# A change to a kernel

A Trainium2 kernel in raw Bass. Each change is traced through the code before it is run; then its result is given, and at the end why.

## The kernel

This version passes the check below. Parts that the changes do not touch are left out, as marked.

~~~python
from contextlib import ExitStack
import numpy as np
import concourse.bass as bass
from concourse import mybir
ALU = mybir.AluOpType
ACT = mybir.ActivationFunctionType
F32 = mybir.dt.float32
F32R = mybir.dt.float32r
AX = mybir.AxisListType
P = 128
B, C, H, W = 8, 64, 32, 32
HALVES = 2
IMAGES = B // HALVES
PIX = H * W
N = IMAGES * PIX
TILES = N // P
BANK = 512
# ... lines 18 to 25 left out
CHUNK = 256
CHUNKS = N // CHUNK
SLOTS = HALVES * CHUNK // P
LOW_GATES = 32
GATE_ROWS = LOW_GATES + 16
LOWEST = -3.0e38
LN_TILES = 4
def spread(ap, axis, count):
    shape = list(ap.shape)
    shape.insert(axis, count)
    return ap.unsqueeze(axis).broadcast_to(shape)
def layer_norm(k, turn, eps, loads, router=None):
    nc, x, xn = k.nc, k.x, k.xn
    WIDE = LN_TILES * P
    STEPS = N // WIDE
    ROWS = LN_TILES * HALVES
    t = turn * STEPS
    s, g = k.ln, k.gt
    with ExitStack() as ctx:
        def sb(name, shape):
            return ctx.enter_context(nc.sbuf_tensor(f"ln{turn}_{name}", shape, F32))
        def ps(name, shape):
            return ctx.enter_context(nc.psum_tensor(f"ln{turn}_{name}", shape, F32))
# ... lines 49 to 54 left out
        if router:
            top_two, w = router
            raw = ps("raw", [P, TILES, HALVES * top_two.experts])
# ... lines 58 to 65 left out
        def cols(i):
            return slice(i * WIDE, (i + 1) * WIDE)
        def staggered(*stages):
            for n in range(STEPS + len(stages) - 1):
                for behind, stage in enumerate(stages):
                    if 0 <= n - behind < STEPS:
                        stage(n - behind)
        @block.tensor
        def _(pe):
# ... lines 75 to 99 left out
            def route(i):
                if i == 0:
                    pe.wait_ge(w.loaded, w.all)
# ... lines 103 to 108 left out
            staggered(means, variances, scales, *([route] if router else []))
# ... lines 110 to 112 left out
        def _(act):
            def squares(i):
                act.wait_ge(s.mean, t + i + 1)
                act.copy(xn[:, cols(i)], mean[:, i % 2, :]).then_inc(s.centred, 1)
# ... lines 117 to 119 left out
            def deviations(i):
                act.wait_ge(s.var, t + i + 1)
                if i >= 2:
                    act.wait_ge(s.scale, t + i - 1)
                act.activation(dev[:, i % 2, :], var[:, i % 2, 0:P], ACT.Sqrt,
                               bias=k.eps[eps][0:ROWS]).then_inc(s.dev, 1)
            def highs(i):
                act.wait_ge(s.normed, t + i + 1)
# ... lines 128 to 135 stand in the diff
        def _(dve):
            def scales(i):
                dve.wait_ge(s.dev, t + i + 1)
                if i >= 2:
                    dve.wait_ge(s.wide, t + i - 1)
                dve.reciprocal(scale[:, i % 2, :], dev[:, i % 2, :]).then_inc(s.scale, 1)
            def norm(i):
# ... lines 143 to 146 left out
            def lows(i):
                for h in range(HALVES):
                    half, other = slice(h * C, (h + 1) * C), slice((1 - h) * C, (2 - h) * C)
                    dve.wait_ge(g.high, (k.mixtures * STEPS + i) * HALVES + h + 1)
                    dve.tensor_tensor(k.parts[other, h, cols(i)], xn[half, cols(i)],
                                      k.parts[half, h, cols(i)].bitcast(F32), ALU.subtract)
            if router:
                staggered(scales, norm, lows)
                dve.wait_ge(g.logits, (k.mixtures + 1) * STEPS)
                dve.tensor_tensor(top_two.logits[:],
                                  raw[:].rearrange("p t (h e) -> p (t h) e", e=top_two.experts),
                                  spread(w.router_bias[:], 1, HALVES * TILES), ALU.add)
            else:
                staggered(scales, norm)
        if router:
            @block.gpsimd
# ... lines 163 to 190 stand in the diff
        def sb(name, *shape):
            return ctx.enter_context(k.nc.sbuf_tensor(f"gt{k.mixtures}_{name}", [P, *shape], F32))
        E, T = m.experts, HALVES * TILES
        self.k, self.experts = k, E
        self.logits = sb("logits", T, E)
        self.gate = k.gate[:, 0:T * E].rearrange("p (t e) -> p t e", e=E)
        self.equal, self.rank = sb("equal", T, E), sb("rank", T, E)
# ... lines 198 to 200 left out
        self.step = k.mixtures * self.PARTS * self.STEPS
    def turn(self, part):
        return self.k.mixtures * self.PARTS + part + 1
    def tiles(self, part):
        start, end = ((0,) + self.TILES)[part:part + 2]
        return slice(start, end), end - start
# ... lines 207 to 210 left out
    def find(self, dve, part, i):
        own, T = self.tiles(part)
        E, logits, best, equal = self.experts, self.logits[:, own, :], self.best[i][:, 0:T], self.equal[:, 0:T, :]
        self.done(dve, dve.tensor_reduce(best, logits, AX.X, ALU.max))
        self.done(dve, dve.tensor_tensor(equal, logits, spread(best, 2, E), ALU.is_equal))
        self.done(dve, dve.tensor_tensor(self.rank[:, 0:T, :], equal, spread(self.k.countdown[:, 0:E], 1, T),
                                         ALU.mult))
    def mark(self, dve, part, i):
        own, T = self.tiles(part)
        logits, hot, rank, place = self.logits[:, own, :], self.one_hot[i][:, 0:T, :], self.rank[:, 0:T, :], self.place[:, 0:T]
        self.done(dve, dve.tensor_reduce(place, rank, AX.X, ALU.max))
        self.done(dve, dve.tensor_tensor(hot, rank, spread(place, 2, self.experts), ALU.is_equal))
        if i == 0:
            self.done(dve, dve.scalar_tensor_tensor(out=logits, in0=hot, scalar=LOWEST, in1=logits,
                                                    op0=ALU.mult, op1=ALU.add))
        else:
            dve.tensor_tensor(self.small[:, 0, 0:T], self.best[1][:, 0:T], self.best[0][:, 0:T],
                              ALU.subtract).then_inc(self.k.gt.gap, 1)
    def exponential(self, act, part):
        act.wait_ge(self.k.gt.gap, self.turn(part))
        T = self.tiles(part)[1]
        act.activation(self.small[:, 1, 0:T], self.small[:, 0, 0:T], ACT.Exp).then_inc(self.k.gt.exp, 1)
    def share(self, dve, part):
        T = self.tiles(part)[1]
        exp, second, total = (self.small[:, i, 0:T] for i in (1, 2, 3))
        dve.wait_ge(self.k.gt.exp, self.turn(part))
        self.done(dve, dve.tensor_scalar(second, exp, 1.0, None, ALU.add))
        self.done(dve, dve.reciprocal(total, second))
        self.done(dve, dve.tensor_tensor(second, exp, total, ALU.mult))
        self.done(dve, dve.tensor_tensor(self.equal[:, 0:T, :], self.one_hot[0][:, 0:T, :],
                                         spread(total, 2, self.experts), ALU.mult))
    def gates(self, dve, part):
        own, T = self.tiles(part)
        self.done(dve, dve.tensor_tensor(self.rank[:, 0:T, :], self.one_hot[1][:, 0:T, :],
                                         spread(self.small[:, 2, 0:T], 2, self.experts), ALU.mult))
        self.done(dve, dve.tensor_tensor(self.gate[:, own, :], self.equal[:, 0:T, :], self.rank[:, 0:T, :], ALU.add))
def mixture(k, turn, m, w, swiglu, top_two, last_layer):
    nc, x = k.nc, k.x
    E = m.experts
    COLS = HALVES * CHUNK
    F = m.hidden // P
    RING = 4
    LAG = 3
    ACTS = 1 if swiglu else F
    PACE = 2 * E // 7
    REST = slice(COLS // 2, COLS)
    split = ((0, slice(0, COLS)),) if swiglu else ((0, slice(0, REST.start)), (1, slice(0, COLS)))
    s = k.mx
    eb, rb, hb, gb, cb, db = (k.mx_base[n] for n in ("expert", "gelu", "swiglu", "tile", "step", "picked"))
    with ExitStack() as ctx:
        def sb(name, shape, dt=F32):
            return ctx.enter_context(nc.sbuf_tensor(f"mx{turn}_{name}", shape, dt))
        def ps(name, shape):
            return ctx.enter_context(nc.psum_tensor(f"mx{turn}_{name}", shape, F32))
# ... lines 265 to 271 stand in the diff
        turned = ps("turned", [E, COLS])
        block = ctx.enter_context(nc.Block())
        def loop(eng, step):
            step(0, 0, None)
            step(1, 1, 0)
            with eng.Fori(1, CHUNKS // 2, 1) as pair:
                step(2 * pair, 0, 2 * pair - 1)
                step(2 * pair + 1, 1, 2 * pair)
        def follows(n, count):
            return not (isinstance(n, int) and n < count)
        @block.tensor
        def _(pe):
            def first_layer(i, e):
                n = i * E + e
                tokens = k.parts[:, :, bass.ds(i * CHUNK, CHUNK)]
                for f in range(2):
                    if follows(n, 2):
                        if swiglu and f == 1:
                            pe.wait_ge(s.hidden, hb + n - 1)
                        else:
                            pe.wait_ge(s.act, gb + (n - 2) * ACTS + f + 1)
                    place = slice((e * 2 + f) * P, (e * 2 + f + 1) * P)
                    pe.matmul(first[:, e % 2, f, :], w.high[:, place], tokens, start=True, stop=False)
                    pe.matmul(first[:, e % 2, f, :], w.low[:, place], tokens,
                              start=False, stop=True).then_inc(s.first, 1)
# ... lines 297 to 308 stand in the diff
                pe.wait_ge(s.low, eb + n + 1)
                if not swiglu:
                    pe.wait_ge(s.low_rest, rb + n + 1)
                if e == 0 and follows(i, 2):
                    pe.wait_ge(s.added, cb + i - 1)
                for f in range(F):
                    for part in (high, low):
                        last = pe.matmul(out[:, bank, :], w.second_parts[:, e * F + f, :],
                                         part[:, e % RING, f, :], start=(e == 0 and f == 0 and part is high),
                                         stop=(e == E - 1 and f == F - 1 and part is low))
                last.then_inc(s.second, 1)
# ... lines 320 to 326 stand in the diff
                                        own_gates[:, q, :], k.identity[:])
                last.then_inc(s.gates_turned, 1)
            def step(i, bank, before):
                for e in range(E):
                    first_layer(i, e)
                    spread_gates(i, e, bank)
                    if e >= LAG:
# ... lines 334 to 340 stand in the diff
            for e in range(E - LAG, E):
                second_layer(CHUNKS - 1, e, 1)
        @block.scalar
        def _(act):
            def activate(i, e):
                n = i * E + e
                for f in range(ACTS):
                    act.wait_ge(s.first, 2 * eb + 2 * n + f + 1)
                    if follows(n, RING) and f == 0:
                        act.wait_ge(s.low, eb + n - RING + 1)
                        if not swiglu:
                            act.wait_ge(s.low_rest, rb + n - RING + 1)
                    if swiglu:
                        ins = act.activation(hidden[:, e % RING, f, :], first[:, e % 2, f, :], ACT.Silu)
                    else:
                        ins = act.activation(hidden[:, e % RING, f, :], first[:, e % 2, f, :], ACT.Gelu,
                                             bias=w.bias1[:, e * F + f:e * F + f + 1])
                    ins.then_inc(s.act, 1)
            def split_high(i, e):
                n = i * E + e
                for f, cols in split:
                    if swiglu:
                        act.wait_ge(s.hidden, hb + n + 1)
                    else:
                        act.wait_ge(s.gated, gb + n * F + f + 1)
# ... lines 366 to 376 stand in the diff
                    activate(i, e)
                    if e > 0:
# ... lines 379 to 385 stand in the diff
        def _(dve):
            def multiply(i, e):
                n = i * E + e
                dve.wait_ge(s.spread, eb + n + 1)
                for f in range(F):
                    own = hidden[:, e % RING, f, :]
                    dve.wait_ge(s.act, gb + n * ACTS + f + 1)
                    dve.tensor_tensor(own, spread_gate[:], own, ALU.mult).then_inc(s.gated, 1)
                if swiglu:
                    dve.wait_ge(s.first, 2 * eb + 2 * n + 2)
                    dve.wait_ge(s.gated, gb + n + 1)
                    dve.tensor_tensor(own, first[:, e % 2, 1, :], own, ALU.mult).then_inc(s.hidden, 1)
            def split_rest(i, e):
# ... lines 399 to 401 left out
                if follows(n, RING):
                    dve.wait_ge(s.second, eb + n - RING + 1)
                dve.tensor_copy(high[:, e % RING, 0, REST], own).then_inc(s.high_rest, 1)
                dve.wait_ge(s.high_rest, rb + n + 1)
                dve.tensor_tensor(low[:, e % RING, 0, REST], own, high[:, e % RING, 0, REST].bitcast(F32),
                                  ALU.subtract).then_inc(s.low_rest, 1)
            def pick_gates(i):
                if follows(i, 1):
                    dve.wait_ge(s.gates_turned, db + i)
# ... lines 411 to 419 stand in the diff
                            dve.wait_ge(s.added_high, HALVES * (cb + i) + h + 1)
                        ins = dve.tensor_tensor(place, place, out[part * C:(part + 1) * C, bank,
# ... lines 422 to 428 stand in the diff
                if n == 2 * PACE:
                    top_two.mark(dve, 1, 0)
                if n == 3 * PACE:
                    top_two.find(dve, 1, 1)
                if n == 4 * PACE:
                    top_two.mark(dve, 1, 1)
                if n == 5 * PACE:
                    top_two.share(dve, 1)
# ... lines 437 to 453 stand in the diff
            dve.memset(k.gate[:, HALVES * TILES * E:(HALVES * TILES + SLOTS) * E], 0.0)
            for i in range(2):
                top_two.find(dve, 0, i)
                top_two.mark(dve, 0, i)
# ... lines 458 to 465 stand in the diff
                n = i * E + e
                for f, cols in split:
                    pool.wait_ge(s.high, gb + n * F + f + 1)
                    last = pool.tensor_tensor(low[:, e % RING, f, cols], hidden[:, e % RING, f, cols],
                                              high[:, e % RING, f, cols].bitcast(F32), ALU.subtract)
                last.then_inc(s.low, 1)
            def step(i, bank, before):
# ... lines 473 to 475 left out
        if last_layer:
            @block.sync
            def _(sp):
                for j in range(IMAGES):
                    sp.wait_ge(s.added, cb + (j + 1) * PIX // CHUNK)
                    store_image(k, sp, j)
                sp.wait_ge(k.stored, 16 * HALVES * IMAGES)
    k.mx_base["expert"] += E * CHUNKS
    k.mx_base["gelu"] += 0 if swiglu else E * CHUNKS
    k.mx_base["swiglu"] += E * CHUNKS if swiglu else 0
    k.mx_base["tile"] += E * CHUNKS * F
    k.mx_base["step"] += CHUNKS
    k.mx_base["picked"] += CHUNKS + 1
def conv0(k, layer, turn):
# ... lines 490 to 492 left out
    GROUPS = TILES // GROUP
    with ExitStack() as ctx:
        def sb(name, shape):
            return ctx.enter_context(nc.sbuf_tensor("c0_" + name, shape, F32))
# ... lines 497 to 505 left out
        qv = sb("qv", [P, TILES, 2 * P])
        key_t = sb("key_t", [P, TILES, P])
        query = sb("query", [P, N])
        key_max, key_sum, key_scale = sb("key_max", [P, IMAGES]), sb("key_sum", [P, IMAGES]), sb("key_scale", [P, IMAGES])
        q_max, q_sum = sb("q_max", [P, TILES, QUADS]), sb("q_sum", [P, TILES, QUADS])
# ... lines 511 to 515 left out
        ps = ctx.enter_context(nc.psum_tensor("c0_ps", [P, 8, BANK], F32))
# ... lines 517 to 521 left out
        def _(pe):
# ... lines 523 to 535 left out
            for g in range(2 * GROUPS):
# ... lines 537 to 540 left out
                if g >= 2:
                    pe.wait_ge(s.turned, g - 1)
# ... lines 543 to 547 left out
                if g == GROUPS + 1:
                    pe.wait_ge(s.turned, GROUPS)
# ... lines 550 to 579 left out
            pe.wait_ge(s.turned, 2 * GROUPS)
            for c in range(N // BANK):
                if c >= 2:
                    pe.wait_ge(s.added, c - 1)
# ... lines 584 to 586 left out
        def _(act):
# ... lines 588 to 599 left out
            for g in range(2 * GROUPS):
# ... lines 601 to 603 left out
                act.copy(to, ps[:, 6 + g % 2, :]).then_inc(s.turned, 1)
# ... lines 605 to 607 left out
        def _(dve):
# ... lines 609 to 618 left out
            for g in range(GROUPS):
                dve.wait_ge(s.qv_ps, g + 1)
                b = 2 + 2 * (g % 2)
                dve.tensor_tensor(qv[:, g * GROUP:(g + 1) * GROUP, :],
                                  ps[:, b:b + 2, :].rearrange("p b (t c) -> p (b t) c", t=2),
                                  spread(bqv[:], 1, GROUP), ALU.add).then_inc(s.qv, 1)
            for r in range(4):
                dve.wait_ge(s.qv, 2 * (r + 1))
                done(dve.tensor_reduce(q_max[:, r * 8:(r + 1) * 8, :], q_quarter(r), AX.X, ALU.max))
                dve.tensor_tensor(q_quarter(r), q_quarter(r), spread(q_max[:, r * 8:(r + 1) * 8, :], 3, HK),
                                  ALU.subtract).then_inc(s.q_shift, 1)
# ... lines 630 to 643 left out
            dve.tensor_reduce(rows[:], context[:], AX.X, ALU.add).then_inc(s.small, 1)
# ... lines 645 to 669 left out
            dve.tensor_copy(gate_row[:].rearrange("p (t c) -> p t c", c=HK),
                            spread(tiny[:, 1, 0:16], 2, HK)).then_inc(s.small, 1)
# ... lines 672 to 675 left out
            dve.tensor_scalar(context_t[:].rearrange("p j c -> p (j c)"), ps[0:HK, 2, :], b_se[0:HK], None,
                              ALU.add).then_inc(s.small, 1)
# ... lines 678 to 683 left out
            for c in range(N // BANK):
                dve.wait_ge(s.out_ps, c + 1)
                place = x[:, c * BANK:(c + 1) * BANK]
                dve.scalar_tensor_tensor(out=place, in0=ps[:, 6 + c % 2, :], scalar=b_rep, in1=place,
                                         op0=ALU.add, op1=ALU.add).then_inc(s.added, 1)
    return turn + 1
def batch_norm(k, halves, gamma, beta):
    nc, xn, s = k.nc, k.xn, k.bn
    with ExitStack() as ctx:
# ... lines 693 to 695 left out
        ps = ctx.enter_context(nc.psum_tensor("bn_ps", [P, 2], F32))
# ... lines 697 to 708 left out
        def _(dve):
# ... lines 710 to 720 left out
            dve.scalar_tensor_tensor(out=own[:, 1:2], in0=own[:, 2:3], scalar=own[:, 2:3], in1=own[:, 3:4],
                                     op0=ALU.mult, op1=ALU.add).then_inc(s.own, 1)
            dve.wait_ge(s.both, 1)
            done(dve.tensor_copy(both[:, 0:2], ps[:]))
            dve.scalar_tensor_tensor(out=both[:, 2:3], in0=both[:, 0:1], scalar=both[:, 0:1], in1=both[:, 1:2],
                                     op0=ALU.mult, op1=ALU.subtract).then_inc(s.neg_var, 1)
# ... lines 727 to 732 left out
def conv1(k, layer, turn):
# ... lines 734 to 737 left out
    PAD = W + 2
# ... lines 739 to 741 left out
    with ExitStack() as ctx:
        def sb(name, shape):
            return ctx.enter_context(nc.sbuf_tensor("c1_" + name, shape, F32))
# ... lines 745 to 756 left out
        ps = ctx.enter_context(nc.psum_tensor("c1_ps", [P, RING, BANK], F32))
# ... lines 758 to 767 left out
        def _(act):
            act.wait_ge(s.cleared, 1)
            for j in range(IMAGES):
                act.copy(padded[:, j, 1:1 + H, 1:1 + W], image[:, j]).then_inc(s.padded, 1)
# ... lines 772 to 777 left out
        def _(pe):
# ... lines 779 to 784 left out
            for c in range(2 * IMAGES):
# ... lines 786 to 788 left out
                if c >= RING:
                    pe.wait_ge(s.added, c - RING + 1)
# ... lines 791 to 796 left out
        def _(dve):
# ... lines 798 to 805 left out
            dve.tensor_reduce(total[:], cells[:].rearrange("p (j c) -> p j c", c=CELLS), AX.X,
                              ALU.add).then_inc(s.total, 1)
# ... lines 808 to 830 left out
            for c in range(2 * IMAGES):
                dve.wait_ge(s.out_ps, c + 1)
                place = x[:, c * BANK:(c + 1) * BANK]
                dve.tensor_tensor(place, place, ps[:, c % RING, :], ALU.add).then_inc(s.added, 1)
    return turn + 1
def conv2(k, layer, turn):
    nc, x, xn, s = k.nc, k.x, k.xn, k.c2
    K, TAPS, A, ATAPS = 5, 25, 3, 9
    PAD = W + 4
    Q = HALVES * CM
    HALF = H // 2
    with ExitStack() as ctx:
        def sb(name, shape):
            return ctx.enter_context(nc.sbuf_tensor("c2_" + name, shape, F32))
# ... lines 845 to 859 left out
        def _(pe):
# ... lines 861 to 872 left out
            for c in range(2 * IMAGES):
                j, y = c // 2, (c % 2) * HALF
                q = slice(j * Q, (j + 1) * Q)
                if c >= 2:
                    pe.wait_ge(s.added, c - 1)
# ... lines 878 to 905 left out
        def _(pool):
# ... lines 907 to 909 left out
            for t in range(1, ATAPS):
                pool.wait_ge(s.product, t + 1)
                pool.wait_ge(s.far, t)
                pool.tensor_tensor(far[:], far[:], product[:, t % 2], ALU.add).then_inc(s.far, 1)
        @block.vector
        def _(dve):
# ... lines 916 to 920 left out
            dve.tensor_reduce(total[:], xn[:].rearrange("p (j n) -> p j n", n=PIX), AX.X,
                              ALU.add).then_inc(s.total, 1)
# ... lines 923 to 942 left out
            for c in range(2 * IMAGES):
                dve.wait_ge(s.out_ps, c + 1)
                place = x[:, c * BANK:(c + 1) * BANK]
                dve.scalar_tensor_tensor(out=place, in0=out_ps[:, c % 2, :], scalar=fuse_b, in1=place,
                                         op0=ALU.add, op1=ALU.add).then_inc(s.added, 1)
# ... lines 948 to 950 left out
QTILES = PIX // P
REACH = 2
XTILES = QTILES + 1
TAP_GROUP = 3
def conv3(k, layer, turn):
    nc, x, xn, s = k.nc, k.x, k.xn, k.c3
    GN = 2
    PAD = W + 2
    HALF = H // 2
    with ExitStack() as ctx:
        def sb(name, shape, dt=F32):
            return ctx.enter_context(nc.sbuf_tensor("c3_" + name, shape, dt))
# ... lines 963 to 991 left out
def offsets(k, PAD, HALF, w_off, off_b, coords, flag):
# ... lines 993 to 996 left out
    with ExitStack() as ctx:
        high, low = (ctx.enter_context(nc.sbuf_tensor(f"c3_padded_{n}", [P, IMAGES, PAD, PAD], F32R))
# ... lines 999 to 1003 left out
        ps = ctx.enter_context(nc.psum_tensor("c3_off_ps", [P, 2, BANK], F32))
        turned = ctx.enter_context(nc.psum_tensor("c3_turned", [P, 4, BANK], F32))
# ... lines 1006 to 1011 left out
        def _(pool):
            pool.memset(w_parts[:, :, ROWS:LOW_ROW].bitcast(F32), 0.0).then_inc(s.filled, 1)
            for j in range(IMAGES):
                for part in (high, low):
                    pool.memset(part[:, j].bitcast(F32), 0.0).then_inc(s.cleared, 1)
        @block.scalar
        def _(act):
            act.wait_ge(k.fetched_sem, k.fetched)
            act.copy(w_parts[:, :, 0:ROWS], w_off[:]).then_inc(s.w_high, 1)
            for j in range(IMAGES):
                act.wait_ge(s.cleared, 2 * j + 2)
                act.copy(inner(high, j), image(j)).then_inc(s.high, 1)
# ... lines 1024 to 1028 left out
        def _(pe):
# ... lines 1030 to 1041 left out
            for t in range(TILES):
# ... lines 1043 to 1045 left out
                if t % PER_BANK == PER_BANK - 1:
                    last.then_inc(s.turned, 1)
# ... lines 1048 to 1050 left out
        def _(dve):
# ... lines 1052 to 1057 left out
            dve.wait_ge(s.w_high, 1)
            dve.tensor_tensor(w_parts[:, :, LOW_ROW:LOW_ROW + ROWS], w_off[:], w_parts[:, :, 0:ROWS].bitcast(F32),
                              ALU.subtract).then_inc(s.w_low, 1)
            for j in range(IMAGES):
                dve.wait_ge(s.high, j + 1)
                dve.tensor_tensor(inner(low, j), image(j), inner(high, j).bitcast(F32),
                                  ALU.subtract).then_inc(s.padded, 1)
            for c in range(N // BANK):
                dve.wait_ge(s.off_high, c + 1)
                own = off[:, c * BANK:(c + 1) * BANK]
                dve.tensor_tensor(own, own, ps[LOW_ROW:LOW_ROW + ROWS, c % 2, :], ALU.add).then_inc(s.off, 1)
            dve.wait_ge(s.turned, TILES // PER_BANK)
# ... lines 1070 to 1082 left out
def sample(k, name, s, blocks, w_deform, coords, base, ints, sums, flag):
    nc, xn = k.nc, k.xn
    items = [(ty, h, q0, q1) for ty in range(QTILES) for h in range(HALVES) for q0, q1 in blocks[ty]]
    first = [i == 0 or items[i - 1][:2] != it[:2] for i, it in enumerate(items)]
    last_of = [i + 1 == len(items) or items[i + 1][:2] != it[:2] for i, it in enumerate(items)]
    G = TAPS // TAP_GROUP
    ITEMS, STEPS, SUMS, VALUES = len(items), len(items) * G, HALVES * QTILES, XTILES * G
    VCOLS = TAP_GROUP * C
    RMAX = max(q1 - q0 + 1 for _, _, q0, q1 in items) * TILE_ROWS
    EDGE = REACH + 1
    assert ITEMS % 2 == 0 and STEPS % 2 == 0
    with ExitStack() as ctx:
        def sb(nm, shape, dt=F32):
            return ctx.enter_context(nc.sbuf_tensor(f"c3_{name}_{nm}", shape, dt))
# ... lines 1097 to 1101 left out
        weights = sb("weights", [P, 2, TAP_GROUP, RMAX * W])
        matrix = sb("matrix", [P, 2, TAP_GROUP, RMAX * W])
        turned = ctx.enter_context(nc.psum_tensor(f"c3_{name}_turned", [P, 2, TAP_GROUP, BANK], F32))
# ... lines 1105 to 1117 left out
        def _(pe):
# ... lines 1119 to 1127 left out
            def turn(j, n):
                q0, q1 = items[n // G][2:]
                pe.wait_ge(s.weights, 1 + j * STEPS + n + 1)
                pe.wait_ge(s.matrix, 1 + j * STEPS + max(n - 1, 0))
# ... lines 1132 to 1135 left out
                last.then_inc(s.turned, 1)
            def multiply(j, n):
                i, g = n // G, n % G
                ty, h, q0, q1 = items[i]
                pe.wait_ge(s.matrix, 1 + j * STEPS + n + 1)
# ... lines 1141 to 1160 left out
        def _(act):
            def body(j):
                act.wait_ge(s.used, 1 + j * STEPS)
                for v in range(VALUES):
                    q, g = v // G, v % G
                    act.wait_ge(s.values_ps, 1 + j * VALUES + v + 1)
                    act.copy(values[:, q, g, :], sum_ps[:, v % 2, 0:HALVES * VCOLS]).then_inc(s.values, 1)
                for n in range(STEPS):
                    q0, q1 = items[n // G][2:]
                    width = (q1 - q0 + 1) * P
                    act.wait_ge(s.turned, 1 + j * STEPS + n + 1)
                    act.wait_ge(s.used, 1 + j * STEPS + max(n - 1, 0))
                    act.copy(matrix[:, n % 2, :, 0:width], turned[:, n % 2, :, 0:width]).then_inc(s.matrix, 1)
            run(act, body)
        @block.gpsimd
        def _(pool):
            def body(j):
                pool.wait_ge(s.position, 1 + j + 1)
                for i, (ty, h, q0, q1) in enumerate(items):
# ... lines 1180 to 1185 left out
                    pool.tensor_tensor(dist[:, i % 2, :, W:W + rows], spread(own[:, :, 0], 2, rows),
                                       spread(ints[:, start:start + rows], 1, TAPS),
                                       ALU.subtract).then_inc(s.dist, 1)
            run(pool, body)
        @block.vector
        def _(dve):
            def body(j):
# ... lines 1193 to 1195 left out
                def negate(i):
                    dve.wait_ge(s.dist, 1 + j * ITEMS + i + 1)
                    dve.wait_ge(s.weights, 1 + j * STEPS + G * max(i - 1, 0))
# ... lines 1199 to 1201 left out
                def hat(i):
                    dve.wait_ge(s.hats, 1 + j * ITEMS + i + 1)
                    dve.tensor_scalar(hats[:, i % 2, :, 0:used(i)], hats[:, i % 2, :, 0:used(i)], 1.0, 0.0,
                                      ALU.add, ALU.max).then_inc(s.hatted, 1)
                def weigh(n):
# ... lines 1207 to 1210 left out
                    dve.wait_ge(s.turned, 1 + j * STEPS + max(n - 1, 0))
                    dve.tensor_tensor(
                        weights[:, n % 2, :, 0:rows * W].rearrange("p t (r c) -> p t r c", c=W),
                        spread(own[:, :, W:W + rows], 3, W), spread(own[:, :, 0:W], 2, rows),
                        ALU.mult).then_inc(s.weights, 1)
                def keep(i):
                    ty, h = items[i][:2]
                    dve.wait_ge(s.used, 1 + j * STEPS + (i + 1) * G)
# ... lines 1219 to 1222 left out
                    else:
                        dve.tensor_tensor(place, place, source, ALU.add).then_inc(s.summed, 1)
# ... lines 1225 to 1228 left out
                dve.tensor_tensor(position[:], coords[:, bass.ds(j * QTILES, QTILES), :],
                                  spread(base[:], 1, QTILES), ALU.add).then_inc(s.position, 1)
# ... lines 1231 to 1246 left out
def group_norm(k, sums, pairs, gamma, beta):
    nc, x, s = k.nc, k.x, k.c3
    STATS = PIX // BANK
    with ExitStack() as ctx:
        def sb(name, shape):
            return ctx.enter_context(nc.sbuf_tensor("gn_" + name, shape, F32))
        y = sb("y", [P, N])
        stats, own, group = sb("stats", [P, IMAGES * STATS, 6]), sb("own", [P, IMAGES, 4]), sb("group", [P, 7, IMAGES])
        ps = ctx.enter_context(nc.psum_tensor("gn_ps", [P, 2, BANK], F32))
# ... lines 1256 to 1269 left out
        def _(act):
            for g in range(N // BANK):
                act.wait_ge(s.y_ps, g + 1)
                act.copy(y[:, g * BANK:(g + 1) * BANK], ps[:, g % 2, :]).then_inc(s.y, 1)
# ... lines 1274 to 1280 left out
        def _(dve):
# ... lines 1282 to 1295 left out
            dve.tensor_tensor(own[:, :, 1], own[:, :, 1], own[:, :, 3], ALU.add).then_inc(s.own, 1)
# ... lines 1297 to 1299 left out
            dve.tensor_tensor(group[:, 2], group[:, 3], group[:, 1], ALU.subtract).then_inc(s.neg_var, 1)
# ... lines 1301 to 1304 left out
            dve.tensor_scalar(group[:, 6], group[:, 4], -1.0, beta, ALU.mult, ALU.add).then_inc(s.affine, 1)
            for j in range(IMAGES):
                dve.wait_ge(s.relu, j + 1)
                place = x[:, j * PIX:(j + 1) * PIX]
                dve.tensor_tensor(place, place, y[:, j * PIX:(j + 1) * PIX], ALU.add)
# ... lines 1310 to 1339 left out
def mixture_loads(k, layer):
    w, ins = k.w, k.ins
    swiglu = layer in (0, 3)
    m = SWIGLU if swiglu else GELU
    E = m.experts
    w.first = w.first_room[:, 0:2 * P * E]
    w.router = w.router_room[:, 0:HALVES * E]
    w.router_bias = w.router_bias_room[:, 0:E]
    copies = [(w.first[0:C], ins[f"f{layer}_first"]), (w.first[C:P], ins[f"f{layer}_first"]),
# ... lines 1349 to 1353 left out
    w.all += 16 * len(copies)
    return [(to, source, w.loaded) for to, source in copies]
def ffn(k, layer, turn, last_layer):
# ... lines 1357 to 1359 left out
    with ExitStack() as ctx:
        k.parts = ctx.enter_context(nc.sbuf_tensor(f"parts{layer}", [P, HALVES, N], F32R))
        w.high = ctx.enter_context(nc.sbuf_tensor(f"high{layer}", [P, 2 * P * m.experts], F32R))
        w.low = ctx.enter_context(nc.sbuf_tensor(f"low{layer}", [P, 2 * P * m.experts], F32R))
        tiles = m.experts * m.hidden // P
        w.second_parts = ctx.enter_context(nc.sbuf_tensor(f"second_parts{layer}", [P, tiles, 2 * C], F32R))
        w.bias2_parts = None if swiglu else ctx.enter_context(
            nc.sbuf_tensor(f"bias2_parts{layer}", [GATE_ROWS, 2 * C], F32R))
        top_two = TopTwo(k, ctx, m)
        layer_norm(k, turn, 1e-5, pending_loads(k), router=(top_two, w))
        mixture(k, k.mixtures, m, w, swiglu, top_two, last_layer)
        k.mixtures += 1
class Network:
    pass
class Weights:
    pass
# ... lines 1376 to 1379 left out
        self.squared = new("ln_squared")
        self.var = new("ln_var")
        self.dev = new("ln_dev")
        self.scale = new("ln_scale")
        self.wide = new("ln_wide")
        self.normed = new("ln_normed")
class GateSignals:
# ... lines 1387 to 1392 stand in the diff
        self.step = new("gt_step")
class MixtureSignals:
    def __init__(self, new):
        self.own_gates = new("mx_own_gates")
        self.gates_turned = new("mx_gates_turned")
        self.gate_high = new("mx_gate_high")
        self.gate_low = new("mx_gate_low")
        self.first = new("mx_first")
        self.spread = new("mx_spread")
# ... lines 1402 to 1404 left out
        self.high = new("mx_high")
        self.high_rest = new("mx_high_rest")
        self.low = new("mx_low")
# ... lines 1408 to 1410 left out
        self.added = new("mx_added")
# ... lines 1412 to 1418 left out
class Conv0Signals:
    def __init__(self, new):
# ... lines 1421 to 1430 left out
        self.turned = new("c0_turned")
# ... lines 1432 to 1436 left out
        self.added = new("c0_added")
        self.step = new("c0_step")
class Conv1Signals:
    def __init__(self, new):
# ... lines 1441 to 1449 left out
        self.added = new("c1_added")
        self.step = new("c1_step")
class Conv2Signals:
    def __init__(self, new):
# ... lines 1454 to 1464 left out
        self.added = new("c2_added")
        self.step = new("c2_step")
class Conv3Signals:
    def __init__(self, new):
# ... lines 1469 to 1471 left out
        self.w_high = new("c3_w_high")
        self.w_low = new("c3_w_low")
        self.high = new("c3_high")
# ... lines 1475 to 1477 left out
        self.turned = new("c3_turned")
# ... lines 1479 to 1490 left out
class SampleSignals:
    def __init__(self, new, name):
# ... lines 1493 to 1499 left out
        self.weights = new(f"{name}_weights")
        self.turned = new(f"{name}_turned")
# ... lines 1502 to 1504 left out
        self.all = [self.staged, self.position, self.values_ps, self.values, self.dist, self.hats, self.hatted, self.weights, self.turned, self.matrix, self.used, self.summed]
def build(nc, ins, out, plan):
    with ExitStack() as ctx:
        def sb(name, shape, dt=F32):
            return ctx.enter_context(nc.sbuf_tensor(name, shape, dt))
        def new(name):
            return ctx.enter_context(nc.semaphore(name))
        k = Network()
        k.nc, k.ins, k.out = nc, ins, out
        k.x = sb("x", [P, N])
        k.xn = sb("xn", [P, N])
        k.gate = sb("gate", [P, (HALVES * TILES + SLOTS) * SWIGLU.experts])
        k.selection = sb("selection", [GATE_ROWS, SWIGLU.experts * P], F32R)
# ... lines 1518 to 1537 left out
        k.w.loaded = ctx.enter_context(nc.semaphore("w_loaded"))
        k.w.all = 0
        k.mixtures = 0
# ... lines 1541 to 1563 left out
def lay_out(inputs):
# ... lines 1565 to 1621 left out
    for layer in (0, 3):
        p = f"L{layer}_ffn_"
        E = SWIGLU.experts
        first = np.stack([f(p + "w1"), f(p + "w2")], axis=1)
# ... lines 1626 to 1631 left out
        E = GELU.experts
# ... lines 1633 to 1647 left out
    ins = {name: nc.dram_tensor(f"in_{name}", a.shape, mybir.dt.from_np(a.dtype), kind="ExternalInput").ap()
           for name, a in arrays.items()}
# ... lines 1650 to 1653 left out
~~~

## The check

Each version is built for the chip and then run in the instruction-level simulator with its race detector on. The run must end, and the outputs must be finite and agree with the reference within bounds. A version can fail by a data race, a semaphore race, a deadlock, NaN or inf, wrong values, a read of memory that it has not written, or a refusal by the build. The simulator fills memory that was never written with NaN and refuses most reads of bytes that still belong to an earlier tile.

## Change 1, to the kernel above

~~~diff
--- before.py
+++ after.py
@@ -128,8 +128,14 @@
                 for h in range(HALVES):
                     half = slice(h * C, (h + 1) * C)
                     act.copy(k.parts[half, h, cols(i)], xn[half, cols(i)]).then_inc(g.high, 1)
+            def weights(i):
+                if i == 0:
+                    act.wait_ge(w.loaded, w.all)
+                size = w.first.shape[1]
+                piece = slice(i * size // STEPS, (i + 1) * size // STEPS)
+                act.copy(w.high[:, piece], w.first[:, piece]).then_inc(g.first_high, 1)
             if router:
-                staggered(squares, deviations, no_stage, highs)
+                staggered(squares, deviations, weights, highs)
             else:
                 staggered(squares, deviations)
         @block.vector
@@ -163,28 +169,28 @@
             def _(pool):
                 size = w.first.shape[1]
                 pool.wait_ge(w.loaded, w.all)
-                pool.tensor_copy(w.high[:, 0:size], w.first[:]).then_inc(g.w_high, 1)
-                pool.wait_ge(g.w_high, 2 * k.mixtures + 1)
-                pool.tensor_tensor(w.low[:, 0:size], w.first[:], w.high[:, 0:size].bitcast(F32), ALU.subtract)
                 second = w.second[:, 0:w.second_parts.shape[1] * C].rearrange("p (n c) -> p n c", c=C)
                 if w.bias2_parts is not None:
                     pool.tensor_copy(w.bias2_parts[:, 0:C], w.bias2[:])
                 pool.tensor_copy(w.second_parts[:, :, 0:C], second).then_inc(g.w_high, 1)
-                pool.wait_ge(g.w_high, 2 * k.mixtures + 2)
+                pool.wait_ge(g.w_high, k.mixtures + 1)
                 pool.tensor_tensor(w.second_parts[:, :, C:2 * C], second, w.second_parts[:, :, 0:C].bitcast(F32),
                                    ALU.subtract)
                 if w.bias2_parts is not None:
                     pool.tensor_tensor(w.bias2_parts[:, C:2 * C], w.bias2[:], w.bias2_parts[:, 0:C].bitcast(F32),
+                                       ALU.subtract)
+                for i in range(STEPS):
+                    pool.wait_ge(g.first_high, k.mixtures * STEPS + i + 1)
+                    piece = slice(i * size // STEPS, (i + 1) * size // STEPS)
+                    pool.tensor_tensor(w.low[:, piece], w.first[:, piece], w.high[:, piece].bitcast(F32),
                                        ALU.subtract)
                 if k.mixtures == 0:
                     E = SWIGLU.experts
                     pool.tensor_tensor(k.selection[:].rearrange("p (e c) -> p e c", c=P),
                                        spread(k.identity[0:GATE_ROWS, 0:E], 2, P),
                                        spread(k.identity[0:GATE_ROWS, LOW_GATES:LOW_GATES + E], 2, P), ALU.add)
-def no_stage(i):
-    pass
 class TopTwo:
-    TILES = (2 * SLOTS, HALVES * TILES)
+    TILES = (3 * SLOTS, HALVES * TILES)
     PARTS = len(TILES)
     STEPS = 17
     def __init__(self, k, ctx, m):
@@ -265,7 +271,7 @@
         hidden = sb("hidden", [P, RING, F, COLS])
         high, low = sb("hidden_high", [P, RING, F, COLS], F32R), sb("hidden_low", [P, RING, F, COLS], F32R)
         own_gates = sb("own_gates", [P, SLOTS, E])
-        gate_parts = sb("gate_parts", [GATE_ROWS, COLS], F32R)
+        gate_parts = sb("gate_parts", [GATE_ROWS, 2, COLS], F32R)
         first = ps("first", [P, 2, 2, COLS])
         spread_gate = ps("spread_gate", [P, COLS])
         out = ps("out", [P, 2, COLS])
@@ -297,12 +303,12 @@
             def spread_gates(i, e, bank):
                 n = i * E + e
                 if e == 0:
-                    pe.wait_ge(s.gate_low, cb + i + 1)
+                    pe.wait_ge(s.gate_low, db + i + 1)
                 if follows(n, 1):
                     pe.wait_ge(s.gated, gb + n * F)
                 if e == E - 1 and not swiglu:
-                    pe.matmul(out[:, bank, :], w.bias2_parts[:], gate_parts[:], start=False, stop=False)
-                pe.matmul(spread_gate[:], k.selection[:, e * P:(e + 1) * P], gate_parts[:],
+                    pe.matmul(out[:, bank, :], w.bias2_parts[:], gate_parts[:, bank, :], start=False, stop=False)
+                pe.matmul(spread_gate[:], k.selection[:, e * P:(e + 1) * P], gate_parts[:, bank, :],
                           start=True, stop=True).then_inc(s.spread, 1)
             def second_layer(i, e, bank):
                 n = i * E + e
@@ -320,7 +326,7 @@
             def turn_gates(i):
                 pe.wait_ge(s.own_gates, db + i + 1)
                 if follows(i, 1):
-                    pe.wait_ge(s.gate_low, cb + i)
+                    pe.wait_ge(s.gate_low, db + i)
                 for q in range(SLOTS):
                     tile, half = q // HALVES, q % HALVES
                     last = pe.transpose(turned[:, half * CHUNK + tile * P:half * CHUNK + (tile + 1) * P],
@@ -334,7 +340,7 @@
                         second_layer(i, e - LAG, bank)
                     elif before is not None:
                         second_layer(before, E - LAG + e, 1 - bank)
-                    if e == E - 2:
+                    if e == E // 2 - 2:
                         turn_gates(i + 1)
             turn_gates(0)
             loop(pe, step)
@@ -366,11 +372,12 @@
                     if follows(n, RING) and f == 0:
                         act.wait_ge(s.second, eb + n - RING + 1)
                     act.copy(high[:, e % RING, f, cols], hidden[:, e % RING, f, cols]).then_inc(s.high, 1)
+            def high_gates(i, bank):
+                act.wait_ge(s.gates_turned, db + i + 1)
+                if follows(i, 2):
+                    act.wait_ge(s.spread, eb + (i - 1) * E)
+                act.copy(gate_parts[0:E, bank, :], turned[:]).then_inc(s.gate_high, 1)
             def step(i, bank, before):
-                act.wait_ge(s.gates_turned, db + i + 1)
-                if before is not None:
-                    act.wait_ge(s.spread, eb + i * E)
-                act.copy(gate_parts[0:E, :], turned[:]).then_inc(s.gate_high, 1)
                 for e in range(E):
                     if isinstance(i, int) and i * E + e == 5 * PACE - 1:
                         top_two.exponential(act, 1)
@@ -379,7 +386,10 @@
                         split_high(i, e - 1)
                     elif before is not None:
                         split_high(before, E - 1)
+                    if e == E // 2:
+                        high_gates(i + 1, 1 - bank)
             top_two.exponential(act, 0)
+            high_gates(0, 0)
             loop(act, step)
             split_high(CHUNKS - 1, E - 1)
         @block.vector
@@ -411,9 +421,9 @@
                 tiles = k.gate[:, bass.ds(i * SLOTS * E, SLOTS * E)]
                 dve.tensor_scalar(own_gates[:].rearrange("p t e -> p (t e)"), tiles, 1.0, None,
                                   ALU.mult).then_inc(s.own_gates, 1)
-            def add(i, bank):
+            def add(i, bank, parts):
                 dve.wait_ge(s.second, eb + (i + 1) * E)
-                for part in range(2):
+                for part in parts:
                     for h in range(HALVES):
                         place = x[h * C:(h + 1) * C, bass.ds(i * CHUNK, CHUNK)]
                         if part == 1:
@@ -422,7 +432,12 @@
                                                                   h * CHUNK:(h + 1) * CHUNK], ALU.add)
                         if part == 0:
                             ins.then_inc(s.added_high, 1)
-                ins.then_inc(s.added, 1)
+                        elif h == HALVES - 1:
+                            ins.then_inc(s.added, 1)
+            def low_gates(i, bank):
+                dve.wait_ge(s.gate_high, db + i + 1)
+                dve.tensor_tensor(gate_parts[LOW_GATES:LOW_GATES + E, bank, :], turned[:],
+                                  gate_parts[0:E, bank, :].bitcast(F32), ALU.subtract).then_inc(s.gate_low, 1)
             def other_gates(n):
                 if n == PACE:
                     top_two.find(dve, 1, 0)
@@ -437,17 +452,16 @@
                 if n == 6 * PACE:
                     top_two.gates(dve, 1)
             def step(i, bank, before):
-                dve.wait_ge(s.gate_high, cb + i + 1)
-                dve.tensor_tensor(gate_parts[LOW_GATES:LOW_GATES + E, :], turned[:],
-                                  gate_parts[0:E, :].bitcast(F32), ALU.subtract).then_inc(s.gate_low, 1)
                 for e in range(E):
                     multiply(i, e)
                     if not swiglu:
                         split_rest(i, e)
-                    if e == E - 3:
+                    if e == 0:
                         pick_gates(i + 1)
-                    if e == LAG + 1 and before is not None:
-                        add(before, 1 - bank)
+                    if e == E // 2 + 1:
+                        low_gates(i + 1, 1 - bank)
+                    if LAG <= e < LAG + 2 and before is not None:
+                        add(before, 1 - bank, [e - LAG])
                     if isinstance(i, int) and i < 2:
                         other_gates(i * E + e)
             dve.memset(gate_parts[:].bitcast(F32), 0.0)
@@ -458,8 +472,9 @@
             top_two.share(dve, 0)
             top_two.gates(dve, 0)
             pick_gates(0)
+            low_gates(0, 0)
             loop(dve, step)
-            add(CHUNKS - 1, 1)
+            add(CHUNKS - 1, 1, [0, 1])
         @block.gpsimd
         def _(pool):
             def split_low(i, e):
@@ -1387,6 +1402,7 @@
     def __init__(self, new):
         self.logits = new("gt_logits")
         self.high = new("gt_high")
+        self.first_high = new("gt_first_high")
         self.w_high = new("gt_w_high")
         self.gap = new("gt_gap")
         self.exp = new("gt_exp")
~~~

### Trace

1. The hunks, in order.
   - LN `act`: a `weights` stage copies `w.high` pieces and increments `g.first_high`.
   - LN `pool`: the `w.high` copy goes, `w_high` counts once per mixture, and `w.low` is made in 8 pieces.
   - `no_stage` is removed, and `TILES` becomes (12, 64).
   - `gate_parts` becomes [48, 2, 512].
   - PE `spread_gates` uses the `db` base and a bank. `turn_gates` uses `db` and moves to `e == E // 2 - 2`.
   - ACT: `high_gates(i + 1, 1 - bank)` runs at `e == E // 2`, plus once before the loop.
   - DVE: `add` is split over e = 3 and 4. `low_gates` is a new function at `E // 2 + 1`. `pick_gates` moves to e = 0.
   - A semaphore `gt_first_high` is added.

2. Constants: STEPS = 4096/512 = 8, CHUNKS = 16, SLOTS = 4, COLS = 512. E is not printed. GATE_ROWS = 48 and LOW_GATES = 32 give E ≤ 16. Slots `e % RING` are guarded by n - RING, which fits E as a multiple of 4. With `PACE = 2 * E // 7` = 1, `exponential(act, 1)` at n = 4 would precede the activation that `mark` at n = 4 depends on, so the passing code implies E of at least 7. E = 8 (PACE 2) is used below, with 16 as a cross-check.

3. LN weights. The size is 256E, and piece i is 32E wide, so 8 pieces tile `w.high` exactly. ACT increments `first_high` to `8 * mixtures + i + 1`, and Pool waits for the same value before it reads the piece. The last piece, i = 7, runs at n = 9 of the 11 trips. `w_high` gets one increment per mixture and the wait is `k.mixtures + 1`. The later mixtures agree: mixture 3 waits for 4 and 25..32.

4. Could ACT block at `w.loaded` while something it owes is needed for the load? The Pool body begins with the same wait, PE `route(0)` has it too, and the ACT body ends with its staggered call. No printed load issue sits behind the new wait. The issuing lines are left out. `w.first` is complete after the wait, and `w.low` does not depend on which engine rounded `w.high`, because it subtracts the stored value. `bias2_parts` is still copied before the `second_parts` copy that increments, and Pool waits on that.

5. Top-two split. Part 0 owns tiles 0..11, which is chunks 0, 1 and 2; part 1 owns 12..63, 52 tiles. `pick_gates(1)` runs at step 0 and `pick_gates(2)` at step 1, e = 0, reading tiles 8..11: part 0 wrote them with `done`. `pick_gates(3)` runs at step 2, n = 2E = 16, after `gates(dve, 1)` at n = 12 (E = 16: 32 after 24). Part 1 previously used 56 tiles, so 52 fits its scratch; 12 fits too. The move to e = 0 would have read unwritten gates at chunk 2 under the old split of 8, but the new 12 covers it.

6. Counts. `own_gates`, `gates_turned`, `gate_high` and `gate_low` each get index 0 before the loop and i + 1 in steps 0..15, which makes 17. `picked` grows by `CHUNKS + 1` = 17. So `db` is the right base for all four, also in the second mixture.

7. Does `turned` get overwritten early? `turn_gates(i)` waits `gate_low >= db + i`, meaning `low_gates(i - 1)` finished. That one waited on `gate_high`, so both readers are done, and ACT and DVE never read the bank together. `own_gates` is rewritten by `pick_gates(i + 1)` after `gates_turned >= db + i + 1`, so transpose i has read it.

8. `gate_parts` banks. `high_gates(0, 0)`; step 0 fills 1 with i = 1; step 1 fills 0 with i = 2, waiting `spread >= eb + E`, so every step 0 spread is complete. Middle: step 6 fills bank 1 for 7 and waits `eb + 6E`, all spreads through step 5, the last reader of bank 1. Last: step 15 fills bank 0 for 16 and waits `eb + 15E`. The bias matmul precedes the last spread of its step, and the Trainium skill's tensor engine page states that matmuls complete in program order. For i = 1 there is no wait, but bank 1 has only been cleared. In `Fori` the index is an expression, so `follows` yields the wait, with i + 1 at least 3.

9. The memset covers both banks, including rows E..31 and those past 32 + E, so the 48-row contraction reads no unwritten bytes. ACT's first write follows the chain own_gates, transpose, gates_turned, which begins after the memset and many `done` waits. PE reads bank i % 2 after `gate_low >= db + i + 1`, which is the count after `low_gates(i)`.

10. Is there a cycle? E = 8, step i. PE after e = 2 needs `own_gates` db + i + 2, which DVE gives at e = 0 after `multiply(i, 0)`, fed by PE e = 0. ACT at e = 4, after `activate(i, 4)`, needs that transpose, which PE issued before `first_layer(i, 3)`. DVE at e = 5 needs `gate_high`, which ACT gives before activation 5, already consumed by `multiply(i, 5)`. PE at the next step's e = 0 needs `gate_low` db + i + 2 from DVE e = 5. At start: DVE pick 0, PE turn 0, ACT high 0, DVE low 0, then PE's first spread. No edge points back. With E = 16 the places are 6, 8, 9, same order.

11. The top-two interleave: `mark(1, 1)` at DVE n = 8 needs activation 8 and `pick_gates(2)`, whose transpose 1 was issued in step 0; ACT's exponential waits at n = 9. DVE share at n = 10 finds it. Nothing new blocks.

12. Split `add`. Part 0 at e = 3 waits `second >= eb + (before + 1) * E`. PE issues `second_layer(before, E - 1)` at e = 2, ahead of the spread that `multiply(i, 3)` already needed. Part 1 at e = 4 waits `added_high` 2(cb + before) + h + 1. `added` increments once, at part 1, h = 1. PE reuses that `out` bank at step i + 1, e = 3, behind `added >= cb + i`. The final call does both parts.

13. The removed step-start waits on ACT (`spread`) and DVE (`gate_high`) guarded the old single buffer. `hidden`, `high`, `low` and `first` keep their own waits on `low`, `second`, `act` and `hidden`, so nothing leaned on the lost ones.

14. Space and operands: PSUM stays at 4 + 1 + 2 + 1 = 8 banks. SBUF grows by 2 KiB; the total cannot be formed. The new ACT copy is SBUF to SBUF, and the DVE subtraction keeps its partitions. One more semaphore joins the list.

15. Weighing: no fault was found. The riskiest new access is ACT's write of `gate_parts[0:E, bank, :]` two chunks ahead, closed by `act.wait_ge(s.spread, eb + (i - 1) * E)`; next is the early `pick_gates(2)`, closed by `TILES = (3 * SLOTS, ...)`. The forecast is a pass, with remaining doubt in the unprinted load lines and the SBUF total.

Verdict before the run: it passes the check (chance of passing: 89 in 100).

### Result

The version passed the check.

## Why change 1 passed

A near version read memory that it had not written, or went out of bounds:

~~~text
RuntimeError: Attempt to read data for sbuf tensor gate (id: 8) accessed memory that's uninitialized
~~~

From that version to this one:

~~~diff
--- before.py
+++ after.py
@@ -191,5 +191,5 @@
                                        spread(k.identity[0:GATE_ROWS, LOW_GATES:LOW_GATES + E], 2, P), ALU.add)
 class TopTwo:
-    TILES = (2 * SLOTS, HALVES * TILES)
+    TILES = (3 * SLOTS, HALVES * TILES)
     PARTS = len(TILES)
     STEPS = 17
~~~

The riskiest place is the early gate fetch. `pick_gates(i + 1)` moved from `e == E - 3` to `e == 0`, so `pick_gates(2)` runs in step 1 at n = E and reads gate tiles 8..11. Part 1 of the gates is written only by `top_two.gates(dve, 1)` at n = `6 * PACE`: 12 when E is 8, 24 when E is 16. Both come after n = E.

`TILES = (3 * SLOTS, HALVES * TILES)` puts tiles 0..11 in part 0, which DVE finishes before the loop. The first fetch from part 1 is then `pick_gates(3)`, at n = 2E (16 or 32), after the write.

The near version differs only in `2 * SLOTS`. Part 0 then ends at tile 7, and the simulator reported an uninitialized read of `sbuf tensor gate`. The message does not name the instruction; the likely reader is `pick_gates(2)` in the first mixture.

The kernel before the change had the same split of 8. It was protected by the late fetch: n = 13 or 29, after 12 or 24.

The deciding rule, that bytes must be written before they are read, comes from the check and the message. The positions come from the code.

On a chip. No chip run of this version is shown, and a pass in the simulator leaves that open.

The trace in hindsight. The forecast was right. Step 5 decided it: it recounted the first fetches against `6 * PACE` and said the old split "would have read unwritten gates at chunk 2", which the near run bears out. Step 15 is false in "two chunks ahead": `high_gates(i + 1, 1 - bank)` writes one chunk ahead of its step; it is the bank's last reader that lies two chunks before the chunk written. E is not printed, so the figures rest on the inferred 8 and the cross-check 16. The load-issuing lines of step 4 and the SBUF total of step 14 were left out; the pass settles that this build fits and that the run ends in the simulator.

To carry over. When a fetch inside a pipelined loop moves earlier, find the first trip at which it reads data still being produced inside that loop, and compare its position with the producer's last write. Check that the part prepared before the loop covers every earlier trip.
